# First full version of the sandwich layer (token-shift recurrence, then a top-2 mixture of experts with pre- and post-norms) as one hand-synchronised five-engine kernel with grouped expert tiles

A Trainium2 kernel in raw Bass, reviewed for correctness before it was run.

## The reference

~~~python
import numpy as np
import jax
import jax.numpy as jnp
def _softmax(x, axis=-1):
    return jax.nn.softmax(x, axis=axis)
def _gelu(x):
    return jax.nn.gelu(x, approximate=True)
def _silu(x):
    return jax.nn.silu(x)
def _sigmoid(x):
    return jax.nn.sigmoid(x)
def _layernorm(x, axis=-1, eps=1e-05):
    m = jnp.mean(x, axis=axis, keepdims=True)
    v = jnp.var(x, axis=axis, keepdims=True)
    return (x - m) / jnp.sqrt(v + eps)
def _scatter_add(tgt, idx, src, axis=0):
    return tgt.at[idx].add(src)
def _segment_sum(src, seg, n):
    return jax.ops.segment_sum(src, seg, n)
kernel_name = 'mk_sandwich_d1_jaxref_r8_a56e11'
def setup_inputs(seed: int=0):
    np.random.seed(seed)
    _w = jnp.asarray
    def _L0_attn_setup():
        import jax, jax.numpy as jnp
        import numpy as np
        DIM = 128
        BATCH = 4
        SEQ = 512
        key = jax.random.key(seed)
        ks = jax.random.split(key, 5)
        s = 1.0 / np.sqrt(DIM)
        x = jax.random.normal(ks[0], (BATCH, SEQ, DIM), dtype=jnp.float32)
        W_in = jax.random.uniform(ks[1], (DIM, DIM), jnp.float32, -s, s)
        b_in = jax.random.uniform(ks[2], (DIM,), jnp.float32, -s, s)
        W_out = jax.random.uniform(ks[3], (DIM, DIM), jnp.float32, -s, s)
        b_out = jax.random.uniform(ks[4], (DIM,), jnp.float32, -s, s)
        decay = jnp.float32(0.25)
        mix = jnp.float32(0.5)
        return {'x': x, 'W_in': W_in, 'b_in': b_in, 'W_out': W_out, 'b_out': b_out, 'decay': decay, 'mix': mix}
    _L0_attn_in = _L0_attn_setup()
    def _L0_ffn_setup():
        import jax, jax.numpy as jnp
        import numpy as np
        E = 8
        TOPK = 2
        D = 128
        F = 512
        B, S = (2, 64)
        def _gmm(x, W, expert_onehot):
            return jnp.einsum('te,td,edf->tf', expert_onehot, x, W)
        key = jax.random.key(seed)
        k1, k2, k3, k4, k5 = jax.random.split(key, 5)
        scale_d = 1.0 / np.sqrt(D)
        scale_f = 1.0 / np.sqrt(F)
        return {'inputs': jax.random.normal(k1, (B, S, D), jnp.float32), 'gate_kernel': jax.random.normal(k2, (D, E), jnp.float32) * scale_d, 'w0': jax.random.normal(k3, (E, D, F), jnp.float32) * scale_d, 'w1': jax.random.normal(k4, (E, D, F), jnp.float32) * scale_d, 'wo': jax.random.normal(k5, (E, F, D), jnp.float32) * scale_f}
    _L0_ffn_in = _L0_ffn_setup()
    _d = {'L0_attn_x': _L0_attn_in['x'], 'L0_attn_W_in': _L0_attn_in['W_in'], 'L0_attn_b_in': _L0_attn_in['b_in'], 'L0_attn_W_out': _L0_attn_in['W_out'], 'L0_attn_b_out': _L0_attn_in['b_out'], 'L0_attn_decay': _L0_attn_in['decay'], 'L0_attn_mix': _L0_attn_in['mix'], 'L0_ffn_gate_kernel': _L0_ffn_in['gate_kernel'], 'L0_ffn_w0': _L0_ffn_in['w0'], 'L0_ffn_w1': _L0_ffn_in['w1'], 'L0_ffn_wo': _L0_ffn_in['wo']}
    _x0 = _d['L0_attn_x']
    _d['L0_attn_x'] = jax.random.normal(jax.random.fold_in(jax.random.key(seed), 1), (8, 512, 128), dtype=_x0.dtype)
    del _x0
    return _d
def reference(L0_attn_x, L0_attn_W_in, L0_attn_b_in, L0_attn_W_out, L0_attn_b_out, L0_attn_decay, L0_attn_mix, L0_ffn_gate_kernel, L0_ffn_w0, L0_ffn_w1, L0_ffn_wo):
    def _L0_attn_ref(x, W_in, b_in, W_out, b_out, decay, mix):
        import jax, jax.numpy as jnp
        import numpy as np
        DIM = 128
        BATCH = 4
        SEQ = 512
        shifted = jnp.pad(x, ((0, 0), (1, 0), (0, 0)))[:, :-1]
        inp = mix * x + (1.0 - mix) * shifted
        h = jax.nn.relu(jnp.einsum('bsd,ed->bse', inp, W_in) + b_in)
        def step(state, h_t):
            state = state * decay + h_t
            return (state, state)
        h_t_major = jnp.swapaxes(h, 0, 1)
        _, states = jax.lax.scan(step, jnp.zeros((x.shape[0], x.shape[2]), x.dtype), h_t_major)
        states = jnp.swapaxes(states, 0, 1)
        return jnp.einsum('bsd,ed->bse', states, W_out) + b_out
    def _L0_ffn_ref(inputs, gate_kernel, w0, w1, wo):
        import jax, jax.numpy as jnp
        import numpy as np
        E = 8
        TOPK = 2
        D = 128
        F = 512
        B, S = (2, 64)
        def _gmm(x, W, expert_onehot):
            return jnp.einsum('te,td,edf->tf', expert_onehot, x, W)
        dtype = inputs.dtype
        gate_logits = jnp.einsum('bsd,de->bse', inputs, gate_kernel)
        weights, selected_experts = jax.lax.top_k(gate_logits, TOPK)
        weights = jax.nn.softmax(weights.astype(jnp.float32), axis=-1).astype(dtype)
        inputs_2d = jnp.reshape(inputs, (-1, D))
        flat_sel = jnp.ravel(selected_experts)
        sort_idx = jnp.argsort(flat_sel)
        rep = jnp.repeat(inputs_2d, TOPK, axis=0)
        sorted_hidden = jnp.take(rep, sort_idx, axis=0)
        T = flat_sel.shape[0]
        group_sizes = jnp.zeros((E,), jnp.int32).at[flat_sel].add(1)
        expert_ids = jnp.repeat(jnp.arange(E), group_sizes, total_repeat_length=T)
        onehot = jax.nn.one_hot(expert_ids, E, dtype=dtype)
        layer_1 = _gmm(sorted_hidden, w0, onehot)
        layer_2 = _gmm(sorted_hidden, w1, onehot)
        intermediate = jax.nn.silu(layer_1) * layer_2
        layer_3 = _gmm(intermediate, wo, onehot)
        unsort = jnp.take(layer_3, jnp.argsort(sort_idx), axis=0)
        combined = unsort * jnp.ravel(weights)[:, None]
        out = jnp.sum(combined.reshape(-1, TOPK, D), axis=1)
        return out.reshape(inputs.shape).astype(dtype)
    x = L0_attn_x
    x = x + _layernorm(_L0_attn_ref(_layernorm(x, axis=-1), L0_attn_W_in, L0_attn_b_in, L0_attn_W_out, L0_attn_b_out, L0_attn_decay, L0_attn_mix), axis=-1)
    x = x + _layernorm(_L0_ffn_ref(_layernorm(x, axis=-1), L0_ffn_gate_kernel, L0_ffn_w0, L0_ffn_w1, L0_ffn_wo), axis=-1)
    return x
_drawn_inputs = setup_inputs
def setup_inputs(seed=0):
    import zlib
    import numpy as np
    out = dict(_drawn_inputs(seed))
    spreads = {}
    factors = {}
    for name, (base, spread) in spreads.items():
        noise = np.random.default_rng([zlib.crc32(name.encode()), seed]).standard_normal(out[name].shape)
        drawn = base * np.exp(spread * noise) if base else spread * noise
        out[name] = jnp.asarray(drawn.astype(out[name].dtype))
    for name, factor in factors.items():
        out[name] = (out[name] * factor).astype(out[name].dtype)
    return out
~~~

## The kernel

A first version; none has passed the check yet.

The kernel runs the whole layer in one launch. The attention-like half and the routing are pipelined over eight batches, three deep. Each token row is scattered in DRAM to its expert's region at a rank found by prefix-sum matmuls, and padded 128-row tiles (72 at most) then run through the expert weights picked by a loaded register. Results are scattered back by pair number, weighted, normalised and added to the resident `x`. All ordering is by counting semaphores, with parity buffers and dynamic loops that keep the code short.

~~~python
from contextlib import ExitStack
import concourse.bass as bass
from concourse import mybir
F32 = mybir.dt.float32
BF16 = mybir.dt.bfloat16
I32 = mybir.dt.int32
U32 = mybir.dt.uint32
ALU = mybir.AluOpType
ACT = mybir.ActivationFunctionType
AX = mybir.AxisListType
P = 128
B, S, D = 8, 512, 128
E, F, K = 8, 512, 2
T = B * S
G = S // P
FC = F // P
EPS = 1e-5
REGION = T + P
ROW = D + 2
UNROLL = 8
TILES = -(-(T * K // P + E - 1) // UNROLL) * UNROLL
SPARE = TILES - T * K // P
NO_PAIR = 2 * K * T
Y_SLOTS = 4
def sandwich_kernel(nc, x_in, w_in_in, b_in_in, w_out_in, b_out_in, decay_in, mix_in,
                    gate_in, w0_in, w1_in, wo_in, out):
    ctx = ExitStack()
    with ctx:
        def sb(name, shape, dt=F32):
            return ctx.enter_context(nc.sbuf_tensor("sb_" + name, shape, dt))
        def sem(name):
            return ctx.enter_context(nc.semaphore(name))
        def pair(name, shape, dt=F32):
            return [sb(f"{name}{n}", shape, dt) for n in range(2)]
        expert_rows = nc.dram_tensor("expert_rows", [E * REGION + SPARE * P, ROW], F32)
        pair_rows = nc.dram_tensor("pair_rows", [T * K, D], F32)
        x = sb("x", [P, B * G, D])
        w0 = sb("w0", [P, E * F])
        w1 = sb("w1", [P, E * F])
        wo = sb("wo", [P, E * FC * D])
        w_in = sb("w_in", [P, D])
        w_out = sb("w_out", [P, D])
        w_inT = sb("w_inT", [P, D])
        w_outT = sb("w_outT", [P, D])
        gate = sb("gate", [P, E])
        b_in = sb("b_in", [P, 1])
        b_out4 = sb("b_out4", [1, G, D])
        decay = sb("decay", [P, 1])
        mix = sb("mix", [P, 1])
        one_minus_mix = sb("one_minus_mix", [P, 1])
        decay_row = sb("decay_row", [P, S])
        ident = sb("ident", [P, P])
        ones_f = sb("ones_f", [P, P])
        ones_b = sb("ones_b", [P, P], BF16)
        before_b = sb("before_b", [P, P], BF16)
        eps = sb("eps", [P, 1])
        expert_i = sb("expert_i", [P, E], I32)
        expert_f = sb("expert_f", [P, E])
        region_f = sb("region_f", [P, E])
        token2_i = sb("token2_i", [P, B * G], I32)
        token2_f = sb("token2_f", [P, B * G])
        tile_i = sb("tile_i", [P, TILES], I32)
        tile_f = sb("tile_f", [P, TILES])
        pad_row = sb("pad_row", [P, ROW])
        stats1, stats2, stats3 = (pair(f"stats{n}_", [P, G, 6]) for n in (1, 2, 3))
        mv1, mv2, mv3 = (pair(f"mv{n}_", [P, G, 2]) for n in (1, 2, 3))
        sd1, sd2, sd3 = (pair(f"sd{n}_", [P, G]) for n in (1, 2, 3))
        rs1, rs2, rs3 = (pair(f"rs{n}_", [P, G]) for n in (1, 2, 3))
        nm2 = pair("nm2_", [P, G])
        xn1 = pair("xn1_", [P, G, D])
        shifted = pair("shifted", [P, S])
        mixed = pair("mixed", [P, S])
        hidden = pair("hidden", [P, S])
        states = pair("states", [P, S])
        normed2 = pair("normed2_", [P, G, D])
        row = pair("row", [P, G, ROW])
        xn2T = pair("xn2T", [P, S])
        top8 = pair("top8_", [P, G, 8])
        choice8 = pair("choice8_", [P, G, 8], U32)
        choice_f = pair("choice_f", [P, K, G])
        onehot = pair("onehot", [P, K, G, E], BF16)
        taken = pair("taken", [P, G + 1, E], BF16)
        rank_f = pair("rank_f", [P, G, E])
        place4 = pair("place4_", [P, K, G, E])
        place = pair("place", [P, K, G], I32)
        logit_gap = sb("logit_gap", [P, B * G])
        weight = sb("weight", [P, K, B * G])
        denom = sb("denom", [P, B * G])
        count = sb("count", [P, E])
        count_i = sb("count_i", [P, E], I32)
        tiles_i = sb("tiles_i", [P, E], I32)
        tiles_f = sb("tiles_f", [P, E])
        ends = sb("ends", [P, E])
        skip = sb("skip", [P, E])
        past = sb("past", [P, TILES, E])
        past_skip = sb("past_skip", [P, TILES, E])
        tile_expert = sb("tile_expert", [P, TILES])
        tile_column = sb("tile_column", [P, TILES])
        tile_column_i = sb("tile_column_i", [P, TILES], I32)
        tile_row = sb("tile_row", [P, TILES])
        tile_row_i = sb("tile_row_i", [P, TILES], I32)
        pad_start = sb("pad_start", [P, E])
        pad_start_i = sb("pad_start_i", [P, E], I32)
        taken_rows = [sb(f"taken_rows{n}", [P, ROW]) for n in range(UNROLL)]
        xeT = pair("xeT", [P, P])
        silu = pair("silu", [P, F])
        gated = pair("gated", [P, F])
        gatedT = pair("gatedT", [P, F])
        y_rows = [sb(f"y_rows{n}", [P, D]) for n in range(Y_SLOTS)]
        y_pair = [sb(f"y_pair{n}", [P, 1], I32) for n in range(Y_SLOTS)]
        pairs_in = pair("pairs_in", [P, G, K, D])
        first_part = pair("first_part", [P, G, D])
        moe = pair("moe", [P, G, D])
        normed4 = pair("normed4_", [P, G, D])
        stats4, mv4 = pair("stats4_", [P, G, 6]), pair("mv4_", [P, G, 2])
        sd4, rs4, nm4 = pair("sd4_", [P, G]), pair("rs4_", [P, G]), pair("nm4_", [P, G])
        bank = [ctx.enter_context(nc.psum_tensor(f"bank{n}", [P, 512], F32)) for n in range(8)]
        p_xn1T, p_hidden, p_attn, p_xn2T, p_gate, p_rank = bank[:6]
        p_xeT, p_l1, p_l2, p_gatedT, p_y = bank[:5]
        s_x0, s_x1, s_x2 = sem("x_batch0_in"), sem("x_batch1_in"), sem("x_rest_in")
        s_small, s_experts_in = sem("small_in"), sem("experts_in")
        s_pool_const, s_pool_step, s_const = sem("pool_const"), sem("pool_step"), sem("const")
        s_wT_ps, s_wT = sem("wT_ps"), sem("wT")
        s_apart = sem("waited_apart")
        names_a = ("stats1 mv1 sd1 rs1 xn1 xn1T_ps shifted mixed hidden_ps hidden states attn_ps "
                   "stats2 mv2 sd2 rs2 nm2 normed2 x1 stats3 mv3 sd3 rs3 xn2 xn2T_ps xn2T gate_ps "
                   "top8 choice onehot taken total rank_ps rank place4 place row_done")
        a = {n: sem("a_" + n) for n in names_a.split()}
        s_sent = [sem("rows_sent_even"), sem("rows_sent_odd")]
        s_count_ps, s_b, s_table, s_pads = sem("count_ps"), sem("b_step"), sem("table"), sem("pads")
        s_exp, s_weights = sem("exp"), sem("weights")
        names_c = "xeT_ps xeT l1_ps l2_ps silu gated gatedT_ps gatedT y_ps y"
        c = {n: sem("c_" + n) for n in names_c.split()}
        s_rows_in = [sem(f"tile_in{n}") for n in range(UNROLL)]
        s_y_sent = [sem(f"y_sent{n}") for n in range(Y_SLOTS)]
        names_d = "first moe stats mv sd rs nm normed out"
        d = {n: sem("d_" + n) for n in names_d.split()}
        s_pairs_in = [sem("pairs_in_even"), sem("pairs_in_odd")]
        s_out = sem("out_written")
        def wait(eng, s, value):
            if not (isinstance(value, int) and value <= 0):
                eng.wait_ge(s, value)
        def wait_apart(eng, s, value):
            eng.wait_ge(s, value).then_inc(s_apart, 1)
        def in_range(n, count):
            return not isinstance(n, int) or 0 <= n < count
        def rounds_of_batches(eng, a_round):
            for i in (0, 1):
                a_round(i, i)
            with eng.Fori(2, B - 1, 2) as i:
                for r in (0, 1):
                    a_round(i + r, r)
            for i in (B, B + 1):
                a_round(i, i % 2)
        def rounds_of_tiles(eng, a_round):
            for k in range(UNROLL):
                a_round(0, k)
            with eng.Fori(UNROLL, TILES - UNROLL + 1, UNROLL) as base:
                for r in range(UNROLL):
                    a_round(base, r)
            for k in range(3):
                a_round(TILES, k)
        def tiles_of(t, b):
            return t[:, bass.ds(b * G, G)]
        block = ctx.enter_context(nc.Block())
        @block.sync
        def _(sp):
            tokens = x_in.rearrange("b (j p) d -> p (b j) d", p=P)
            sp.dma_start(x[:, 0:G], tokens[:, 0:G]).then_inc(s_x0, 16)
            sp.dma_start(x[:, G:2 * G], tokens[:, G:2 * G]).then_inc(s_x1, 16)
            sp.dma_start(x[:, 2 * G:], tokens[:, 2 * G:]).then_inc(s_x2, 16)
            sp.dma_start(w0[:].rearrange("p (e f) -> p e f", e=E),
                         w0_in.rearrange("e d f -> d e f")).then_inc(s_experts_in, 16)
            sp.dma_start(w1[:].rearrange("p (e f) -> p e f", e=E),
                         w1_in.rearrange("e d f -> d e f")).then_inc(s_experts_in, 16)
            sp.dma_start(wo[:].rearrange("p (e c n) -> p e c n", e=E, c=FC),
                         wo_in.rearrange("e (c p) n -> p e c n", p=P)).then_inc(s_experts_in, 16)
            sp.wait_ge(s_b, 2)
            for e in range(E):
                first = sp.value_load(pad_start_i[0:1, e:e + 1], min_val=e * REGION,
                                      max_val=e * REGION + T)
                sp.dma_start(expert_rows[bass.ds(first, P), :], pad_row[:]).then_inc(s_pads, 16)
            sp.wait_ge(s_sent[0], 16 * K * G * (B // 2))
            sp.wait_ge(s_sent[1], 16 * K * G * (B // 2) + 16 * SPARE)
            sp.wait_ge(s_pads, 16 * E)
            sp.wait_ge(s_table, 1)
            def load_tile(t, r):
                first = sp.value_load(tile_row_i[0:1, bass.ds(t, 1)], min_val=0,
                                      max_val=E * REGION + (SPARE - 1) * P)
                sp.dma_start(taken_rows[r][:],
                             expert_rows[bass.ds(first, P), :]).then_inc(s_rows_in[r], 16)
            for r in range(UNROLL):
                load_tile(r, r)
            with sp.Fori(UNROLL, TILES - UNROLL + 1, UNROLL) as base:
                for r in range(UNROLL):
                    sp.wait_ge(c["y"], base + (r - UNROLL + 1))
                    load_tile(base + r, r)
            for n in range(Y_SLOTS):
                sp.wait_ge(s_y_sent[n], 16 * (TILES // Y_SLOTS))
            pairs = pair_rows[:].rearrange("(b j p k) d -> b p j k d", b=B, p=P, k=K)
            results = out.rearrange("b (j p) d -> b p j d", p=P)
            def load_pairs(b, par):
                sp.dma_start(pairs_in[par][:], pairs[bass.ds(b, 1)].rearrange(
                    "o p j k d -> (o p) j k d")).then_inc(s_pairs_in[par], 16)
            def store(b):
                sp.wait_ge(d["out"], b + 1)
                sp.dma_start(results[bass.ds(b, 1)].rearrange("o p j d -> (o p) j d"),
                             tiles_of(x, b)).then_inc(s_out, 16)
            for b in (0, 1):
                load_pairs(b, b)
            with sp.Fori(2, B - 1, 2) as b:
                for r in (0, 1):
                    sp.wait_ge(d["moe"], b + (r - 1))
                    load_pairs(b + r, r)
                for r in (0, 1):
                    store(b + (r - 2))
            for b in (B - 2, B - 1):
                store(b)
            sp.wait_ge(s_out, 16 * B)
        @block.gpsimd
        def _(pool):
            pool.memset(ident[:], 0.0)
            pool.memset(before_b[:], 1.0)
            pool.memset(ones_f[:], 1.0)
            pool.memset(ones_b[:], 1.0)
            pool.memset(pad_row[:], 0.0).then_inc(s_pool_step, 1)
            pool.wait_ge(s_pool_step, 1)
            pool.affine_select(out=ident[:], in_=ident[:], compare_op=ALU.not_equal, fill=1.0,
                               base=0, pattern=[[-1, P]], channel_multiplier=1)
            pool.affine_select(out=before_b[:], in_=before_b[:], compare_op=ALU.is_gt, fill=0.0,
                               base=0, pattern=[[1, P]], channel_multiplier=-1)
            pool.memset(pad_row[:, D:D + 1], float(NO_PAIR))
            pool.iota(expert_i[:], pattern=[[1, E]], base=0, channel_multiplier=0)
            pool.iota(token2_i[:], pattern=[[2 * P, B * G]], base=0, channel_multiplier=2)
            pool.iota(tile_i[:], pattern=[[1, TILES]], base=0,
                      channel_multiplier=0).then_inc(s_pool_const, 1)
            pool.wait_ge(s_pool_const, 1)
            for n in range(SPARE):
                first = E * REGION + n * P
                pool.dma_start(expert_rows[first:first + P, :], pad_row[:]).then_inc(s_sent[1], 16)
            def a_round(i, par):
                b = i - 2
                if in_range(b, B):
                    wait_apart(pool, a["place"], b + 1)
                    for j in range(G):
                        for k in range(K):
                            pool.indirect_dma_start(
                                expert_rows[:, :],
                                bass.IndirectOffsetOnAxis(ap=place[par][:, k, j:j + 1], axis=0),
                                row[par][:, j, :], None).then_inc(s_sent[par], 16)
            rounds_of_batches(pool, a_round)
            def c_round(base, r):
                t = base + (r - 3)
                if in_range(t, TILES):
                    slot = (r - 3) % Y_SLOTS
                    wait_apart(pool, c["y"], t + 1)
                    pool.indirect_dma_start(
                        pair_rows[:, :], bass.IndirectOffsetOnAxis(ap=y_pair[slot][:, 0:1], axis=0),
                        y_rows[slot][:], None, bounds_check=T * K - 1,
                        oob_is_err=False).then_inc(s_y_sent[slot], 16)
            rounds_of_tiles(pool, c_round)
        @block.scalar
        def _(act):
            act.dma_start(w_in[:], w_in_in).then_inc(s_small, 16)
            act.dma_start(w_out[:], w_out_in).then_inc(s_small, 16)
            act.dma_start(gate[:], gate_in).then_inc(s_small, 16)
            act.dma_start(b_in[:], b_in_in.rearrange("(p o) -> p o", o=1)).then_inc(s_small, 16)
            for j in range(G):
                act.dma_start(b_out4[0:1, j, :],
                              b_out_in.rearrange("(o n) -> o n", o=1)).then_inc(s_small, 16)
            for to, of in ((decay, decay_in), (mix, mix_in)):
                act.dma_start(to[:], of.rearrange("(o n) -> o n", o=1).broadcast_to(
                    [P, 1])).then_inc(s_small, 16)
            act.wait_ge(s_const, 1)
            def root(sd, mv, b, name_in, name_out):
                act.wait_ge(a[name_in], b + 1)
                act.activation(sd[:], mv[:, :, 1], ACT.Sqrt, bias=eps[:]).then_inc(a[name_out], 1)
            def a_round(i, par):
                b = i - 2
                if in_range(b, B):
                    act.wait_ge(a["xn2T_ps"], b + 1)
                    act.activation(xn2T[par][:], p_xn2T[:], ACT.Copy).then_inc(a["xn2T"], 1)
                if in_range(i, B):
                    root(sd1[par], mv1[par], i, "mv1", "sd1")
                b = i - 1
                if in_range(b, B):
                    root(sd2[1 - par], mv2[1 - par], b, "mv2", "sd2")
                if in_range(i, B):
                    act.wait_ge(a["xn1T_ps"], i + 1)
                    act.activation(shifted[par][:, 1:S], p_xn1T[:, 0:S - 1], ACT.Copy,
                                   scale=one_minus_mix[:]).then_inc(a["shifted"], 1)
                if in_range(b, B):
                    act.wait_ge(a["nm2"], b + 1)
                    for j in range(G):
                        last = act.activation(
                            normed2[1 - par][:, j, :], p_attn[:, j * D:(j + 1) * D], ACT.Identity,
                            scale=rs2[1 - par][:, j:j + 1], bias=nm2[1 - par][:, j:j + 1])
                    last.then_inc(a["normed2"], 1)
                if in_range(i, B):
                    act.wait_ge(a["hidden_ps"], i + 1)
                    act.activation(hidden[par][:], p_hidden[:], ACT.Relu,
                                   bias=b_in[:]).then_inc(a["hidden"], 1)
                if in_range(b, B):
                    root(sd3[1 - par], mv3[1 - par], b, "mv3", "sd3")
            rounds_of_batches(act, a_round)
            act.wait_ge(a["row_done"], B)
            act.activation(weight[:, 1, :], logit_gap[:], ACT.Exp).then_inc(s_exp, 1)
            def c_round(base, r):
                t = base + (r - 1)
                if in_range(t, TILES):
                    act.wait_ge(c["l1_ps"], t + 1)
                    act.activation(silu[(r - 1) % 2][:], p_l1[:],
                                   ACT.Silu).then_inc(c["silu"], 1)
                t = base + (r - 2)
                if in_range(t, TILES):
                    act.wait_ge(c["gatedT_ps"], t + 1)
                    act.activation(gatedT[r % 2][:], p_gatedT[:],
                                   ACT.Copy).then_inc(c["gatedT"], 1)
                t = base + r
                if in_range(t, TILES):
                    act.wait_ge(c["xeT_ps"], t + 1)
                    act.activation(xeT[r % 2][:], p_xeT[:, 0:P], ACT.Copy).then_inc(c["xeT"], 1)
            rounds_of_tiles(act, c_round)
            def weigh_first(b, par):
                act.wait_ge(s_pairs_in[par], 8 * (b - par) + 16)
                for j in range(G):
                    last = act.activation(first_part[par][:, j, :], pairs_in[par][:, j, 0, :],
                                          ACT.Copy, scale=weight[:, 0, bass.ds(b * G + j, 1)])
                last.then_inc(d["first"], 1)
            def d_round(i, par):
                if in_range(i, B):
                    weigh_first(i, par)
                    act.wait_ge(d["mv"], i + 1)
                    act.activation(sd4[par][:], mv4[par][:, :, 1], ACT.Sqrt,
                                   bias=eps[:]).then_inc(d["sd"], 1)
                b = i - 1
                if in_range(b, B):
                    act.wait_ge(d["nm"], b + 1)
                    for j in range(G):
                        last = act.activation(
                            normed4[1 - par][:, j, :], moe[1 - par][:, j, :], ACT.Identity,
                            scale=rs4[1 - par][:, j:j + 1], bias=nm4[1 - par][:, j:j + 1])
                    last.then_inc(d["normed"], 1)
            rounds_of_batches(act, d_round)
        @block.vector
        def _(dve):
            dve.memset(eps[:], EPS)
            for par in (0, 1):
                dve.memset(shifted[par][:, 0:1], 0.0)
            dve.memset(taken[0][:, G, :], 0.0)
            dve.wait_ge(s_pool_const, 1)
            dve.tensor_copy(expert_f[:], expert_i[:])
            dve.tensor_scalar(region_f[:], expert_i[:], float(REGION), None, ALU.mult)
            dve.tensor_copy(token2_f[:], token2_i[:])
            dve.tensor_copy(tile_f[:], tile_i[:])
            dve.wait_ge(s_small, 16 * (4 + G + 2))
            dve.tensor_scalar(decay_row[:].rearrange("p (j n) -> p j n", j=G),
                              ones_f[:, None, :].broadcast_to([P, G, P]), decay[:], None, ALU.mult)
            dve.tensor_scalar(one_minus_mix[:], mix[:], -1.0, 1.0, ALU.mult,
                              ALU.add).then_inc(s_const, 1)
            dve.wait_ge(s_const, 1)
            dve.wait_ge(s_wT_ps, 1)
            dve.tensor_copy(w_inT[:], p_hidden[:, 0:D])
            dve.tensor_copy(w_outT[:], p_hidden[:, D:2 * D]).then_inc(s_wT, 1)
            def row_stats(stats, mv, rows, b, s_stats, s_mv):
                for j in range(G):
                    last = dve.bn_stats(stats[:, j, :], rows(j))
                last.then_inc(s_stats, 1)
                wait_apart(dve, s_stats, b + 1)
                for j in range(G):
                    last = dve.bn_aggr(mv[:, j, :], stats[:, j, :])
                last.then_inc(s_mv, 1)
            def inverse(rs, sd, b, s_sd, s_rs):
                dve.wait_ge(s_sd, b + 1)
                dve.reciprocal(rs[:], sd[:]).then_inc(s_rs, 1)
                dve.wait_ge(s_rs, b + 1)
            def minus_mean_over_sd(nm, mv, rs, s_nm):
                dve.scalar_tensor_tensor(out=nm[:], in0=mv[:, :, 0], scalar=-1.0, in1=rs[:],
                                         op0=ALU.mult, op1=ALU.mult).then_inc(s_nm, 1)
            def normalise(to, of, mv, rs, s_done):
                for j in range(G):
                    last = dve.tensor_scalar(to(j), of(j), mv[:, j, 0:1], rs[:, j:j + 1],
                                             ALU.subtract, ALU.mult)
                last.then_inc(s_done, 1)
            def x_tile(b):
                return lambda j: x[:, bass.ds(b * G + j, 1), :].rearrange("p o d -> p (o d)")
            def a_round(i, par):
                now, one, two = i, i - 1, i - 2
                p1 = 1 - par
                if in_range(now, B):
                    if isinstance(i, int):
                        dve.wait_ge((s_x0, s_x1)[i], 16)
                    row_stats(stats1[par], mv1[par], x_tile(now), now, a["stats1"], a["mv1"])
                if in_range(one, B):
                    wait_apart(dve, a["attn_ps"], one + 1)
                    row_stats(stats2[p1], mv2[p1], lambda j: p_attn[:, j * D:(j + 1) * D], one,
                              a["stats2"], a["mv2"])
                if in_range(now, B):
                    inverse(rs1[par], sd1[par], now, a["sd1"], a["rs1"])
                    normalise(lambda j: xn1[par][:, j, :], x_tile(now), mv1[par], rs1[par],
                              a["xn1"])
                if in_range(one, B):
                    inverse(rs2[p1], sd2[p1], one, a["sd2"], a["rs2"])
                    minus_mean_over_sd(nm2[p1], mv2[p1], rs2[p1], a["nm2"])
                if in_range(two, B):
                    choose(two, par)
                if in_range(now, B):
                    dve.wait_ge(a["shifted"], now + 1)
                    dve.scalar_tensor_tensor(out=mixed[par][:], in0=p_xn1T[:], scalar=mix[:],
                                             in1=shifted[par][:], op0=ALU.mult,
                                             op1=ALU.add).then_inc(a["mixed"], 1)
                if in_range(one, B):
                    dve.wait_ge(a["normed2"], one + 1)
                    dve.tensor_tensor(tiles_of(x, one), tiles_of(x, one), normed2[p1][:],
                                      ALU.add).then_inc(a["x1"], 1)
                    wait_apart(dve, a["x1"], one + 1)
                    row_stats(stats3[p1], mv3[p1], x_tile(one), one, a["stats3"], a["mv3"])
                if in_range(now, B):
                    dve.wait_ge(a["hidden"], now + 1)
                    dve.tensor_tensor_scan(states[par][:], decay_row[:], hidden[par][:], 0.0,
                                           ALU.mult, ALU.add).then_inc(a["states"], 1)
                if in_range(one, B):
                    inverse(rs3[p1], sd3[p1], one, a["sd3"], a["rs3"])
                    if p1:
                        wait(dve, s_sent[1], 8 * K * G * (one - 1) + 16 * SPARE)
                    else:
                        wait(dve, s_sent[0], 8 * K * G * one)
                    normalise(lambda j: row[p1][:, j, 0:D], x_tile(one), mv3[p1], rs3[p1],
                              a["xn2"])
                if in_range(two, B):
                    find_places(two, par)
            def choose(b, par):
                wait_apart(dve, a["gate_ps"], b + 1)
                logits = p_gate[:, 0:G * E].rearrange("p (j e) -> p j e", j=G)
                for j in range(G):
                    last = dve.max(top8[par][:, j, :], logits[:, j, :])
                last.then_inc(a["top8"], 1)
                wait_apart(dve, a["top8"], b + 1)
                for j in range(G):
                    last = dve.max_index(choice8[par][:, j, :], top8[par][:, j, :],
                                         logits[:, j, :])
                last.then_inc(a["choice"], 1)
                dve.tensor_tensor(logit_gap[:, bass.ds(b * G, G)], top8[par][:, :, 1],
                                  top8[par][:, :, 0], ALU.subtract)
                dve.wait_ge(a["choice"], b + 1)
                dve.tensor_copy(choice_f[par][:],
                                choice8[par][:, :, 0:K].rearrange("p j k -> p k j")
                                ).then_inc(a["row_done"], 1)
                dve.wait_ge(a["row_done"], b + 1)
                dve.tensor_tensor(
                    onehot[par][:].rearrange("p k j e -> p (k j) e"),
                    expert_f[:, None, :].broadcast_to([P, K * G, E]),
                    choice_f[par][:].rearrange("p k j -> p (k j)")[:, :, None].broadcast_to(
                        [P, K * G, E]), ALU.is_equal).then_inc(a["onehot"], 1)
                dve.tensor_copy(row[par][:, :, D + 1], choice_f[par][:, 0, :])
                dve.tensor_copy(row[par][:, :, D], token2_f[:, bass.ds(b * G, G)])
                dve.wait_ge(a["onehot"], b + 1)
                dve.tensor_tensor(taken[par][:, 0:G, :], onehot[par][:, 0], onehot[par][:, 1],
                                  ALU.add).then_inc(a["taken"], 1)
                dve.wait_ge(a["taken"], b + 1)
                with nc.allow_low_precision("whole numbers up to 32"):
                    dve.tensor_reduce(taken[1 - par][:, G, :],
                                      taken[par][:].rearrange("p j e -> p e j"), axis=AX.X,
                                      op=ALU.add).then_inc(a["total"], 1)
            def find_places(b, par):
                dve.wait_ge(a["rank_ps"], b + 1)
                dve.tensor_tensor(rank_f[par][:],
                                  p_rank[:, 0:G * E].rearrange("p (j e) -> p j e", j=G),
                                  region_f[:, None, :].broadcast_to([P, G, E]),
                                  ALU.add).then_inc(a["rank"], 1)
                dve.wait_ge(a["rank"], b + 1)
                for k in range(K):
                    last = dve.tensor_tensor(place4[par][:, k], onehot[par][:, k], rank_f[par][:],
                                             ALU.mult)
                last.then_inc(a["place4"], 1)
                dve.wait_ge(a["place4"], b + 1)
                with nc.allow_low_precision("whole numbers below 2 ** 24"):
                    dve.tensor_reduce(place[par][:], place4[par][:], axis=AX.X,
                                      op=ALU.add).then_inc(a["place"], 1)
            for i in (0, 1):
                a_round(i, i)
            dve.wait_ge(s_x2, 16)
            with dve.Fori(2, B - 1, 2) as i:
                for r in (0, 1):
                    a_round(i + r, r)
            for i in (B, B + 1):
                a_round(i, i % 2)
            steps = [0]
            def step(ins):
                steps[0] += 1
                ins.then_inc(s_b, 1)
                dve.wait_ge(s_b, steps[0])
            dve.wait_ge(s_count_ps, 1)
            dve.tensor_tensor(pad_start_i[:], p_rank[:, 0:E], region_f[:], ALU.add)
            step(dve.tensor_scalar(count_i[:], p_rank[:, 0:E], float(P - 1), None, ALU.add))
            step(dve.tensor_scalar(tiles_i[:], count_i[:], P.bit_length() - 1, None,
                                   ALU.arith_shift_right))
            step(dve.tensor_copy(tiles_f[:], tiles_i[:]))
            step(dve.tensor_tensor_scan(ends[:], ones_f[:, 0:E], tiles_f[:], 0.0, ALU.mult,
                                        ALU.add))
            dve.tensor_scalar(skip[:], tiles_f[:], -float(P), float(REGION), ALU.mult, ALU.add)
            step(dve.tensor_tensor(past[:], tile_f[:, :, None].broadcast_to([P, TILES, E]),
                                   ends[:, None, :].broadcast_to([P, TILES, E]), ALU.is_ge))
            dve.tensor_reduce(tile_expert[:], past[:], axis=AX.X, op=ALU.add)
            step(dve.tensor_tensor(past_skip[:], past[:],
                                   skip[:, None, :].broadcast_to([P, TILES, E]), ALU.mult))
            step(dve.tensor_reduce(tile_row[:], past_skip[:], axis=AX.X, op=ALU.add))
            dve.tensor_scalar(tile_column_i[:], tile_expert[:], float(E - 1), float(F), ALU.min,
                              ALU.mult)
            dve.scalar_tensor_tensor(out=tile_row_i[:], in0=tile_f[:], scalar=float(P),
                                     in1=tile_row[:], op0=ALU.mult,
                                     op1=ALU.add).then_inc(s_table, 1)
            dve.wait_ge(s_exp, 1)
            step(dve.tensor_scalar(denom[:], weight[:, 1, :], 1.0, None, ALU.add))
            step(dve.reciprocal(weight[:, 0, :], denom[:]))
            step(dve.tensor_tensor(weight[:, 1, :], weight[:, 1, :], weight[:, 0, :], ALU.mult))
            def c_round(base, r):
                t = base + (r - 1)
                if in_range(t, TILES):
                    dve.wait_ge(c["silu"], t + 1)
                    dve.wait_ge(c["l2_ps"], t + 1)
                    dve.tensor_tensor(gated[(r - 1) % 2][:], p_l2[:], silu[(r - 1) % 2][:],
                                      ALU.mult).then_inc(c["gated"], 1)
                t = base + (r - 3)
                if in_range(t, TILES):
                    slot = (r - 3) % Y_SLOTS
                    dve.wait_ge(c["y_ps"], t + 1)
                    wait(dve, s_y_sent[slot],
                         (16 // Y_SLOTS) * base + 16 * ((r - 3) // Y_SLOTS))
                    source = taken_rows[(r - 3) % UNROLL]
                    dve.scalar_tensor_tensor(
                        out=y_pair[slot][:], in0=source[:, D + 1:D + 2],
                        scalar=tile_expert[:, bass.ds(t, 1)], in1=source[:, D:D + 1],
                        op0=ALU.not_equal, op1=ALU.add)
                    dve.tensor_copy(y_rows[slot][:], p_y[:, 0:D]).then_inc(c["y"], 1)
            rounds_of_tiles(dve, c_round)
            def d_round(i, par):
                one, two = i - 1, i - 2
                if in_range(i, B):
                    dve.wait_ge(d["first"], i + 1)
                    wait(dve, d["normed"], i - 1)
                    for j in range(G):
                        last = dve.scalar_tensor_tensor(
                            out=moe[par][:, j, :], in0=pairs_in[par][:, j, 1, :],
                            scalar=weight[:, 1, bass.ds(i * G + j, 1)],
                            in1=first_part[par][:, j, :], op0=ALU.mult, op1=ALU.add)
                    last.then_inc(d["moe"], 1)
                    wait_apart(dve, d["moe"], i + 1)
                    row_stats(stats4[par], mv4[par], lambda j: moe[par][:, j, :], i, d["stats"],
                              d["mv"])
                if in_range(one, B):
                    inverse(rs4[1 - par], sd4[1 - par], one, d["sd"], d["rs"])
                    minus_mean_over_sd(nm4[1 - par], mv4[1 - par], rs4[1 - par], d["nm"])
                if in_range(two, B):
                    dve.wait_ge(d["normed"], two + 1)
                    dve.tensor_tensor(tiles_of(x, two), tiles_of(x, two), normed4[par][:],
                                      ALU.add).then_inc(d["out"], 1)
            rounds_of_batches(dve, d_round)
        @block.tensor
        def _(pe):
            pe.wait_ge(s_pool_const, 1)
            pe.wait_ge(s_small, 16 * (4 + G + 2))
            pe.transpose(p_hidden[:, 0:D], w_in[:], ident[:])
            pe.transpose(p_hidden[:, D:2 * D], w_out[:], ident[:]).then_inc(s_wT_ps, 1)
            pe.wait_ge(s_wT, 1)
            def a_round(i, par):
                b = i - 2
                if in_range(b, B):
                    pe.wait_ge(a["xn2"], b + 1)
                    for j in range(G):
                        last = pe.transpose(p_xn2T[:, j * P:(j + 1) * P], row[par][:, j, 0:D],
                                            ident[:])
                    last.then_inc(a["xn2T_ps"], 1)
                    pe.wait_ge(a["xn2T"], b + 1)
                    for j in range(G):
                        last = pe.matmul(p_gate[:, j * E:(j + 1) * E],
                                         xn2T[par][:, j * P:(j + 1) * P], gate[:], start=True,
                                         stop=True)
                    last.then_inc(a["gate_ps"], 1)
                if in_range(i, B):
                    pe.wait_ge(a["xn1"], i + 1)
                    for j in range(G):
                        last = pe.transpose(p_xn1T[:, j * P:(j + 1) * P], xn1[par][:, j, :],
                                            ident[:])
                    last.then_inc(a["xn1T_ps"], 1)
                if in_range(b, B):
                    pe.wait_ge(a["total"], b + 1)
                    pe.matmul(p_rank[:, 0:G * E], before_b[:],
                              taken[par][:, 0:G, :].rearrange("p j e -> p (j e)"), start=True,
                              stop=False)
                    for j in range(G - 1):
                        pe.matmul(p_rank[:, (j + 1) * E:G * E], ones_b[:],
                                  taken[par][:, j:j + 1, :].broadcast_to([P, G - 1 - j, E]),
                                  start=False, stop=False)
                    pe.matmul(p_rank[:, 0:G * E], ones_b[:],
                              taken[par][:, G:G + 1, :].broadcast_to([P, G, E]), start=False,
                              stop=True).then_inc(a["rank_ps"], 1)
                if in_range(i, B):
                    pe.wait_ge(a["mixed"], i + 1)
                    pe.matmul(p_hidden[:], w_inT[:], mixed[par][:], start=True,
                              stop=True).then_inc(a["hidden_ps"], 1)
                    pe.wait_ge(a["states"], i + 1)
                    pe.matmul(p_attn[:], ones_f[0:1, :],
                              b_out4[:].rearrange("o j n -> o (j n)"), start=True, stop=False)
                    for j in range(G):
                        last = pe.matmul(p_attn[:, j * D:(j + 1) * D],
                                         states[par][:, j * P:(j + 1) * P], w_outT[:],
                                         start=False, stop=(j == G - 1))
                    last.then_inc(a["attn_ps"], 1)
            rounds_of_batches(pe, a_round)
            pe.wait_ge(a["place"], B)
            pe.matmul(p_rank[:, 0:E], ones_b[:], taken[B % 2][:, G, :], start=True,
                      stop=True).then_inc(s_count_ps, 1)
            pe.wait_ge(s_table, 1)
            pe.wait_ge(s_experts_in, 16 * 3)
            def column_of(t):
                return pe.value_load(tile_column_i[0:1, bass.ds(t, 1)], min_val=0,
                                     max_val=(E - 1) * F)
            def c_round(base, r):
                t = base + (r - 1)
                if in_range(t, TILES):
                    column = column_of(t)
                    pe.wait_ge(c["xeT"], t + 1)
                    wait(pe, c["silu"], t)
                    pe.matmul(p_l1[:], xeT[(r - 1) % 2][:], w0[:, bass.ds(column, F)],
                              start=True, stop=True).then_inc(c["l1_ps"], 1)
                    wait(pe, c["gated"], t)
                    pe.matmul(p_l2[:], xeT[(r - 1) % 2][:], w1[:, bass.ds(column, F)],
                              start=True, stop=True).then_inc(c["l2_ps"], 1)
                t = base + (r - 2)
                if in_range(t, TILES):
                    pe.wait_ge(c["gated"], t + 1)
                    wait(pe, c["gatedT"], t)
                    for n in range(FC):
                        last = pe.transpose(p_gatedT[:, n * P:(n + 1) * P],
                                            gated[r % 2][:, n * P:(n + 1) * P], ident[:])
                    last.then_inc(c["gatedT_ps"], 1)
                t = base + (r - 3)
                if in_range(t, TILES):
                    column = column_of(t)
                    pe.wait_ge(c["gatedT"], t + 1)
                    wait(pe, c["y"], t)
                    for n in range(FC):
                        last = pe.matmul(p_y[:, 0:D],
                                         gatedT[(r - 3) % 2][:, n * P:(n + 1) * P],
                                         wo[:, bass.ds(column + n * D, D)], start=(n == 0),
                                         stop=(n == FC - 1))
                    last.then_inc(c["y_ps"], 1)
                t = base + r
                if in_range(t, TILES):
                    pe.wait_ge(s_rows_in[r % UNROLL],
                               (16 // UNROLL) * base + 16 * (r // UNROLL + 1))
                    pe.transpose(p_xeT[:, 0:P], taken_rows[r % UNROLL][:, 0:D],
                                 ident[:]).then_inc(c["xeT_ps"], 1)
            rounds_of_tiles(pe, c_round)
_INS = ["L0_attn_x", "L0_attn_W_in", "L0_attn_b_in", "L0_attn_W_out", "L0_attn_b_out",
        "L0_attn_decay", "L0_attn_mix", "L0_ffn_gate_kernel", "L0_ffn_w0", "L0_ffn_w1",
        "L0_ffn_wo"]
def kernel(**inputs):
    import numpy as np
    import concourse.bacc as bacc
    from concourse import mybir as _mybir
    from concourse.bass_utils import run_bass_kernel_spmd
    nc = bacc.Bacc("TRN2", target_bir_lowering=False, num_devices=1)
    arrays, args = {}, []
    for name in _INS:
        array = np.ascontiguousarray(inputs[name]).reshape(np.shape(inputs[name]) or (1,))
        arrays["in_" + name] = array
        args.append(nc.dram_tensor("in_" + name, array.shape, _mybir.dt.from_np(array.dtype),
                                   kind="ExternalInput").ap())
    out = nc.dram_tensor("out_dram", (B, S, D), F32, kind="ExternalOutput").ap()
    sandwich_kernel(nc, *args, out)
    r = run_bass_kernel_spmd(nc, [arrays], core_ids=[0])
    return r.results[0]["out_dram"]
~~~

## The check

The check is the build for the chip, then a run in the instruction-level simulator with its race detector on. The run must end, and the outputs must be finite and agree with the reference within bounds. The ways it can end:

A. it passes
B. a data race: two accesses to the same memory (SBUF, PSUM or DRAM) that nothing orders, a PSUM bank conflict among them
C. a semaphore race: a wait that different increments can meet, or an increment or clear that is not ordered with a wait and can change what the wait sees
D. deadlock or hang: instructions wait on each other for ever, whether the build finds the cycle, the simulator stops, or the run times out
E. NaN or inf turns up in an output or on the way
F. wrong values: finite, but they differ from the reference by more than the check allows
G. a read of memory that was never written or still holds another tile's data, or an access out of bounds
H. the build refuses the kernel: no space, an operand or instruction that the hardware rules do not allow, or a check of the builder such as low-precision accumulation
I. the chip stops the program with an error

## The review, before the run

**Loop coverage.** `Fori(2, B - 1, 2)` gives 2, 4, 6, so batches 0..7 plus drain rounds 8 and 9 are covered. `Fori(UNROLL, TILES - UNROLL + 1, UNROLL)` gives 8..64, so tiles 0..71 are covered. The `t-3` stage ends at 71 in the three tail rounds.

**Tile arithmetic.** TILES is 72 and SPARE is 8. The need is 64 to 71 tiles, so spare offsets are 0..7, inside `(SPARE - 1) * P`. Each expert gets 128 pad rows after its count, so a last tile reads only written rows. Pads carry 16384, above `bounds_check=T * K - 1`, and are dropped. Their other columns are zero, so no NaN arises.

**PSUM, phase A.**
- `p_xn1T`: PE rewrites it after `xn1` of the next round. DVE issues that after reading the bank itself and after waiting for `shifted`.
- `p_attn`: ACT reads after `nm2`, hence after DVE's statistics. PE rewrites after `states`, which follows DVE's wait on `normed2`.
- `p_gate` is protected by the next `xn2`, and `p_rank` by the next `total`. The count matmul waits for `place` at B.
- Accumulation is sound. `p_rank` and `p_attn` open with one `start=True` over every column used, then accumulate. In `p_gate` a later start clears bits, not data, as the Trainium skill states under "PSUM — Partial Sum Buffer".

**PSUM, phase C.** Banks 0–4 are reused after `s_table`, when all phase A readers are done. Each write waits for the previous tile's reader: `silu` for l1, `gated` for l2, then `gatedT`, `y` and `xeT`. Every such wait is met by the previous round, so there is no cycle.

**Scatter reuse.** Each batch adds 128 to `s_sent[par]`. The DVE wait is `8*K*G*one` for even batches, and `8*K*G*(one-1) + 16*SPARE` for odd ones. Batch 2 needs 128; batch 3 needs 128+128=256; batch 7 needs 512. All match. This wait also protects columns D and D+1 and `place[par]`, which are written later.

**Tile slots.** `s_rows_in` waits for 2·base+16, which is exact. `s_y_sent` waits for 4·base+16·((r-3)//4), which equals 16·(t//4) with negative floors included. SP reloads a slot at `c["y"]` ≥ t-7, after tile t-8's last reader.

**Same-engine reads.** Every dependent DVE pair has a semaphore wait between or after an in-order later increment, among them `top8`, `choice`, `row_done`, `onehot`, `taken`, `rank`, `place4`, `x1`, `rs*`, `s_b`.

**Weights.** `s_weights` is never used. The order still holds: the DVE waits on `s_b` before any `gated` or `y`, and ACT reaches `weigh_first` only through PE, Pool and SP signals that follow those.

**Phase D.** `pairs_in` reloads after `moe` of b-2. `moe[par]` is rewritten after `normed` reaches i-1. SP loads b and b+1 before storing b-2 and b-1, so nothing blocks.

**Values.** Counts are at most 32 in bf16 and row numbers are below 2^24, so both are exact. Running totals alternate, and batch 7 leaves the final one in `taken[0]`, as `taken[B % 2]` expects. Weight transposes, token order and the `2*token+k` pair index are consistent. A near tie between second and third expert could flip, but fp32 makes that unlikely.

**Space.** SBUF use is roughly 150 KiB per partition, with eight banks and about 90 semaphores.

**Least trust.** Several `indirect_dma_start` scatters into `expert_rows`, and the pad writes from SP, are in flight together. Their rows are disjoint by rank, but a checker that takes the whole destination as written would object.

Next come builder rules. The dynamic per-partition scalars (`tile_expert[:, bass.ds(t, 1)]`, `weight[:, 0, bass.ds(...)]`) may be refused. So may the three-dimensional broadcast operands set against a flat `p_rank` slice, or the size-1 merges such as `(o p)`. No line shown settles these.

Chances: A 54, B 13, C 3, D 4, E 2, F 5, G 3, H 15, I 1.
Forecast: A.

## The result

The version passed the check.

## Why

The check passed. No earlier try and no run with a part left out is shown, so every "would have broken" below comes from the code and was not run.

**Scatter buffers.** `row[par]` and `place[par]` are read by eight scatters per batch while DVE prepares the next batch of that parity. DVE waits with `wait(dve, s_sent[1], 8 * K * G * (one - 1) + 16 * SPARE)` or `wait(dve, s_sent[0], 8 * K * G * one)` before it rewrites them. Batch 2 needs 64·2 = 128, which is batch 0's 8·16. Batch 3 needs 128 + 128 = 256, which is the eight spare pads plus batch 1.

Several DMAs share each semaphore, yet the wait is for the full sum. The next scatters of that parity come only after `place`, which follows this wait, so no later DMA can fill the count. Without `+ 16 * SPARE`, batch 3 would need 128. The spare pads alone supply that, so `row[1]` could be overwritten while batch 1 was still being sent.

**Tile slots.** `taken_rows` and `y_rows` have one semaphore per slot. The Trainium skill, "DMA: Bandwidth & Descriptors", warns that two DMAs in flight on one semaphore can let a wait pass early. The wait `(16 // Y_SLOTS) * base + 16 * ((r - 3) // Y_SLOTS)` equals 16·floor(t/4), exactly the earlier sends of that slot. SP reloads tile t's slot at `c["y"]` ≥ t-7, when tile t-8 has been read by PE and DVE.

**Padding and dropped rows.** There are 8192 pairs over eight experts, so 64 to 71 tiles are needed, rounded up to 72. Unused tiles start 0 to 7 times P rows into the spare region. Each expert's rows from its count on are covered by 128 pad rows, so a tile reads only written memory. A pad's pair number is 16384 or 16385, above `bounds_check=T * K - 1`.

The count comes from `taken[B % 2]`. Batch 7 has parity 1 and writes its total to `taken[1 - par]`, which is `taken[0]`. With `taken[1]` the total would stop at batch 6. Wherever batch 7 had sent rows to an expert, pads would land on real rows.

**PSUM.** `p_attn` opens with the bias matmul, `start=True` over all 512 columns, and the four slice matmuls use `start=False`. A `start=True` on a slice would have overwritten the bias there. Two engines read `p_attn`: DVE first for its statistics, then ACT after `nm2`. `p_xn1T` is read by ACT, then by DVE after `dve.wait_ge(a["shifted"], now + 1)`.

PE rewrites `p_hidden` only after the next `mixed`, which DVE issues after waiting for `hidden`. For `p_xn2T`, PE itself waits for `a["xn2T"]` in the same round. DVE has waited for the last `shifted`, `hidden` and `normed2`, and PE for the last `xn2T`, so banks 0 to 4 are free when `s_table` lets phase C start.

**No cycle.** In phase C, PE's round R needs from ACT and DVE only work that they reach by their round R-1, and from SP the load of tile R, which waits for no later `y` than that of tile R-8. In phase D, SP loads batches b and b+1 before it waits to store b-2 and b-1. DVE cannot produce `out` for b-1 before it has handled b+1, so storing first would have left the two waiting on each other.

**Not settled.** The pass shows that the detector accepted the concurrent scatters and pad writes, whose rows are disjoint. It does not show how close any token's second and third experts came to a tie, nor which waits are more than is needed. `s_weights` is declared and never used.

## On a chip

The code puts an increment on almost every step of several engines, and the Trainium skill, "VectorE: DVE Perf Modes", names a trn2 bug in which high-rate semaphore increments from one engine can deadlock another. Whether this kernel comes near that is not run. Small differences of arithmetic on the chip could also change a near-tied expert choice, and nothing shown settles how near the ties are.

## The review in hindsight

The forecast was right. The step that decided it was replacing symbols by numbers: `s_sent` at 128, 256 and 512, `s_y_sent` at 16·(t//4) with negative floors included, and the `c["y"]` threshold of t-7. Those are places where an off-by-one is easy to miss while the values stay symbolic, and each came out exact.

The review has real gaps. Its PSUM list for phase A leaves out `p_hidden` and `p_xn2T`, and it states that "all phase A readers are done" without the lines that prove it. Most parity buffers in SBUF (`xn1`, `mixed`, `states`, `xeT`, `gated`) are not walked either. They are safe: DVE waits for `attn_ps` before the next `states` of that parity, for example, and `l2_ps` of tile t follows PE's transposes of tile t-2.

The place it trusted least, scatters and pad writes in flight together in `expert_rows`, was accepted. Its doubts about broadcast shapes and dynamic scalars were left open and labelled so; the build has now answered them.

## What to carry to other kernels

When several DMAs share a semaphore, write out the wait value for the first few reuses and check two things: it equals the sum of all earlier increments, and no later DMA on that semaphore can start before the wait has been met. If that cannot be shown, give each slot in flight its own semaphore and make the same two checks there. In a pipelined kernel, list every PSUM bank and parity buffer with its last reader on each engine and the wait that orders that reader before the next write, including banks that a later phase uses under another name.
